# A change to a kernel

A Trainium2 kernel in raw Bass. Each change is traced through the code before it is run; then its result is given, and at the end why.

## The inputs

From the reference program:

~~~python
kernel_name = 'mk_adj_preln_d1_adj_r2_1bf779'
_drawn_inputs = setup_inputs
def setup_inputs(seed: int=0):
    np.random.seed(seed)
    _w = jnp.asarray
    def _rec_inputs():
        import jax
        import jax.numpy as jnp
        _gk = jax.random.key(seed)
        x = 0.0002141 + 1 * jax.random.normal(jax.random.fold_in(_gk, 1), (128, 64, 384), jnp.float32)
        _a = jax.random.bernoulli(jax.random.fold_in(_gk, 2), 0.125, (128, 64, 64))
        _a = jnp.logical_or(_a, jnp.swapaxes(_a, -1, -2))
        _a = jnp.logical_or(_a, jnp.eye(64, dtype=bool))
        adj = _a.astype(jnp.int32)
        return (x, adj)
    x, adj = _rec_inputs()
    def _L0_gnn_setup():
        import jax, jax.numpy as jnp
        import numpy as np
        B, S, HID, DEP, DS, NTYPES = (8, 128, 384, 64, 384, 45)
        NEG = -1000000000.0
        key = jax.random.key(seed)
        ks = jax.random.split(key, 10)
        sc = lambda fan_in: 1.0 / np.sqrt(fan_in)
        return {'h': jax.random.normal(ks[0], (B, S, HID), dtype=jnp.float32), 'dep_type_matrix': jax.random.randint(ks[1], (B, S, S), 0, NTYPES), 'dep_emb_table': jax.random.normal(ks[2], (NTYPES, DEP), dtype=jnp.float32), 'W1_w': jax.random.normal(ks[3], (HID + DEP, DS), dtype=jnp.float32) * sc(HID + DEP), 'W1_b': jnp.zeros((DS,), dtype=jnp.float32), 'W2_w': jax.random.normal(ks[4], (HID + DEP, DS), dtype=jnp.float32) * sc(HID + DEP), 'W2_b': jnp.zeros((DS,), dtype=jnp.float32), 'gcn_w': jax.random.normal(ks[5], (HID, HID), dtype=jnp.float32) * sc(HID), 'gcn_b': jnp.zeros((HID,), dtype=jnp.float32), 'Wo_w': jax.random.normal(ks[6], (DS, HID), dtype=jnp.float32) * sc(DS), 'Wo_b': jnp.zeros((HID,), dtype=jnp.float32)}
    _L0_gnn_all = _L0_gnn_setup()
    _L0_gnn_in = {k: v for k, v in _L0_gnn_all.items() if k in ('dep_emb_table', 'W1_w', 'W1_b', 'W2_w', 'W2_b', 'gcn_w', 'gcn_b', 'Wo_w', 'Wo_b')}
    del _L0_gnn_all
    return {'x': x, 'adj': adj, 'L0_gnn_dep_emb_table': _L0_gnn_in['dep_emb_table'], 'L0_gnn_W1_w': _L0_gnn_in['W1_w'], 'L0_gnn_W1_b': _L0_gnn_in['W1_b'], 'L0_gnn_W2_w': _L0_gnn_in['W2_w'], 'L0_gnn_W2_b': _L0_gnn_in['W2_b'], 'L0_gnn_gcn_w': _L0_gnn_in['gcn_w'], 'L0_gnn_gcn_b': _L0_gnn_in['gcn_b'], 'L0_gnn_Wo_w': _L0_gnn_in['Wo_w'], 'L0_gnn_Wo_b': _L0_gnn_in['Wo_b']}
def setup_inputs(seed=0):
    import zlib
    import numpy as np
    out = dict(_drawn_inputs(seed))
    spreads = {'L0_gnn_W1_b': (0.0, 0.1),
     'L0_gnn_W2_b': (0.0, 0.1),
     'L0_gnn_gcn_b': (0.0, 0.1),
     'L0_gnn_Wo_b': (0.0, 0.1)}
    factors = {}
    for name, (base, spread) in spreads.items():
        noise = np.random.default_rng([zlib.crc32(name.encode()), seed]).standard_normal(out[name].shape)
        drawn = base * np.exp(spread * noise) if base else spread * noise
        out[name] = jnp.asarray(drawn.astype(out[name].dtype))
    for name, factor in factors.items():
        out[name] = (out[name] * factor).astype(out[name].dtype)
    return out
~~~

## The kernel

This version passes the check below. Parts that the changes do not touch are left out, as marked.

~~~python
import concourse.bass as bass
from concourse import mybir
from contextlib import ExitStack
def gnn_layer_program(nc, x, adj, emb, W1, b1, W2, b2, gcn_w, gcn_b, Wo, bo, out):
    f32, f16, i32 = mybir.dt.float32, mybir.dt.float16, mybir.dt.int32
    ALU, ACT, AX = mybir.AluOpType, mybir.ActivationFunctionType, mybir.AxisListType
    ABSMAX, MAX = bass.bass_isa.ReduceOp.absmax, bass.bass_isa.ReduceOp.max
    P = 128
    GRAPHS, S, D = x.shape
    NT, DE = emb.shape
    DC = D // P
    KT = 4
    GT = P // S
    N = KT * P
    NSUP = GRAPHS * S // N
    EDGE = 1
    EPS = 1e-5
    HIDDEN = -1e30
    H_SCALE = 2.0 ** 10
    W_TOP = 2.0 ** 13
    PROJ = 2.0 ** -18
    A_SCALE = 2.0 ** 14
    Z_DOWN = 2.0 ** -14
    Y_SCALE = H_SCALE * PROJ
    S_SCALE = Y_SCALE * H_SCALE
    TINY = 2.0 ** -40
    EXP_MASK = 0x7F800000
    EXP_FLIP = 254 << 23
    COEF_STEPS = 20
    TYPED = range(EDGE + 1, NT)
    x_rows = x.rearrange("(s k g) i d -> s (g i) k d", s=NSUP, k=KT, g=GT)
    out_rows = out.rearrange("(s k g) i d -> s (g i) k d", s=NSUP, k=KT, g=GT)
    adj_rows = adj.rearrange("(t g) i j -> (g i) t j", g=GT)
    ctx = ExitStack()
    with ctx:
        def sb(name, shape, dt=f32):
            return ctx.enter_context(nc.sbuf_tensor(name, shape, dt))
        def sem(name):
            return ctx.enter_context(nc.semaphore(name))
        w1_dep = sb("w1_dep", [DE, D])
        w2_dep = sb("w2_dep", [DE, D])
        e_col = sb("e_col", [DE, 1])
        b1_col = sb("b1_col", [P, DC])
        b2_col = sb("b2_col", [P, DC])
        p_col = sb("p_col", [P, DC])
        q_col = sb("q_col", [P, DC])
        pq_col = sb("pq_col", [P, DC])
        pair_vec = sb("pair_vec", [P, 2, DC])
        pq_all = sb("pq_all", [P, 1])
        gcn_raw = sb("gcn_raw", [P, DC, D + 1])
        wo_raw = sb("wo_raw", [P, DC, D])
        bo_all = sb("bo_all", [P, 1, D])
        ident = sb("ident", [P, P])
        ones = sb("ones", [P, P])
        peak_part = sb("peak_part", [P, DC + 3])
        peak_all = sb("peak_all", [P, DC + 3])
        peak = sb("peak", [P, 3])
        peak_bits = sb("peak_bits", [P, 3], i32)
        top_type = sb("top_type", [P, 1])
        top_all = sb("top_all", [P, 1])
        has_types = sb("has_types", [P, 1], i32)
        flip_bits = sb("flip_bits", [P, 3], i32)
        unscale = sb("unscale", [P, 3])
        scale = sb("scale", [P, 3])
# ... lines 65 to 69 left out
        pair_bias = sb("pair_bias", [P, DC])
# ... lines 71 to 78 left out
        x_all = sb("x_all", [P, NSUP, KT, D])
        adj_all = sb("adj_all", [P, NSUP * KT, S], i32)[:, :, :]
        bias_all = adj_all.bitcast(f32)
        w1_raw, w2_raw, w1T, w2T = (x_all[:, NSUP - 4 + n, 0:DC, :] for n in range(4))
        m_raw = w1_raw
        stats6 = sb("stats6", [P, KT, 6])
        var_d = sb("var_d", [P, KT])[:, :]
# ... lines 86 to 89 left out
        const_all = sb("const_all", [P, len(const_values), KT])
# ... lines 91 to 96 left out
        g32 = sb("g32", [P, DC, N])
        g_hi = sb("g_hi", [P, DC, N], f16)
        g_lo = sb("g_lo", [P, DC, N], f16)
# ... lines 100 to 102 left out
        edge_bias = sb("edge_bias", [P, KT, P])
# ... lines 104 to 121 left out
        ty_term = ty_misc[:, DC * P + KT * S:DC * P + 2 * KT * S].rearrange("p (k j) -> p k j", k=KT)
# ... lines 123 to 136 left out
        bank = [ctx.enter_context(nc.psum_tensor(f"bank{i}", [P, 512], f32)) for i in range(8)]
        G_BANK, Z_BANK, HG_BANK, T_BANK, O_BANK = (0, 1, 2), (3, 4, 5), (0, 1, 2, 3), (4, 5, 0), (1, 2, 3, 4)
        score_bank, attT_bank = bank[6], bank[7]
        names = """w1_loaded w2_loaded dep_loaded gcn_loaded wo_loaded bo_loaded adj_loaded adj0_loaded x_loaded
            ident_zeroed ident_made ones_made cross_hidden w_transposed w_copied
            pq_projected pq_biased pq_multiplied m_done vectors_done m_copied vectors_copied
            weight_peaks m_peaks weight_peaks_all m_peaks_all scale_step weight_scales_ready m_scale_ready
# ... lines 144 to 149 left out
            ty_emb_loaded ty_pe_setup ty_dve_setup ty_free ty_loaded ty_stats_ready ty_coef_ready ty_h_ready
            ty_t_done ty_hT_ready ty_rows_done ty_rows_ready ty_staged ty_column_done ty_dve_step ty_equal_done ty_term_done ty_added row_ready""".split()
        sems = {n: sem(n) for n in names}
        (w1_loaded, w2_loaded, dep_loaded, gcn_loaded, wo_loaded, bo_loaded, adj_loaded, adj0_loaded, x_loaded,
         ident_zeroed, ident_made, ones_made, cross_hidden, w_transposed, w_copied, pq_projected, pq_biased,
         pq_multiplied, m_done, vectors_done, m_copied, vectors_copied, weight_peaks, m_peaks,
         weight_peaks_all, m_peaks_all, scale_step, weight_scales_ready, m_scale_ready, m_high, m_split,
# ... lines 157 to 165 left out
        LAST = NSUP - 1
        SC_M, SC_WO, SC_GCN = 0, 1, 2
        def typed(eng):
            eng.wait_ge(types_known, 1)
            return eng.If(eng.value_load(has_types[0:1, 0:1], min_val=0, max_val=1))
        @block.sync
        def _(sp):
            def load_x(s):
                sp.dma_start(x_all[:, s, :, :], x_rows[s, :, :, :]).then_inc(x_loaded, 16)
            def store_out(s):
                sp.wait_ge(o_added, KT * (s + 1))
                sp.dma_start(out_rows[s, :, :, :], x_all[:, s, :, :]).then_inc(stored, 16)
            sp.dma_start(w1_raw, W1[0:D, :].rearrange("(c p) e -> p c e", p=P)).then_inc(w1_loaded, 16)
            load_x(0)
            for s in range(1, 4):
                sp.wait_ge(x_loaded, 16 * s)
                load_x(s)
            with typed(sp):
                sp.dma_start(ty_emb[:, :], emb).then_inc(ty_emb_loaded, 16)
                with sp.Fori(0, NSUP) as s:
                    sp.wait_ge(ty_free, s + 1)
                    sp.dma_start(ty_x, x_rows[s, :, :, :]).then_inc(ty_loaded, 16)
                    sp.dma_start(ty_types, adj_rows[:, bass.ds(KT * s, KT), :]).then_inc(ty_loaded, 16)
                sp.wait_ge(ty_free, NSUP + 1)
            with sp.Fori(0, NSUP - 4) as s:
                sp.wait_ge(x_loaded, 16 * (s + 4))
                load_x(s + 4)
                store_out(s)
            with sp.Fori(NSUP - 4, LAST) as s:
                store_out(s)
            for k in range(KT):
                sp.wait_ge(o_added, KT * LAST + k + 1)
                sp.dma_start(out_rows[LAST, :, k, :], x_all[:, LAST, k, :]).then_inc(stored, 16)
            sp.wait_ge(stored, 16 * (LAST + KT))
        @block.gpsimd
        def _(pool):
            nc.gpsimd.memset(ident[:, :], 0.0).then_inc(ident_zeroed, 1)
            nc.gpsimd.memset(ones[:, :], 1.0).then_inc(ones_made, 1)
            nc.gpsimd.memset(edge_bias[:, :, :], 2 * HIDDEN).then_inc(cross_hidden, 1)
            pool.wait_ge(ident_zeroed, 1)
            nc.gpsimd.affine_select(out=ident[:, :], in_=ident[:, :], compare_op=ALU.not_equal, fill=1.0,
                                    base=0, pattern=[[-1, P]], channel_multiplier=1).then_inc(ident_made, 1)
# ... lines 208 to 234 left out
            def main_coefficients(s):
                pool.wait_ge(stats_ready, s + 1)
                if not isinstance(s, int) or s >= 1:
                    pool.wait_ge(h_ready, s)
                coefficients(s, stats6, ln_mul, ln_add, coef_ready)
            def edge_masks(s):
                for g in range(GT):
                    rows = slice(g * S, (g + 1) * S)
                    nc.gpsimd.tensor_tensor(edge_bias[rows, :, g * S:(g + 1) * S],
                                            bias_all[rows, bass.ds(KT * s, KT), :],
                                            ones[rows, 0:S].unsqueeze(1).broadcast_to([S, KT, S]),
                                            ALU.mult).then_inc(edge_ready, 1)
                pool.wait_ge(edge_ready, GT * (s + 1))
            for n, value in enumerate(const_values.values()):
                ins = nc.gpsimd.memset(const_all[:, n, :], value)
            ins.then_inc(consts_made, 1)
            pool.wait_ge(consts_made, 1)
            pool.wait_ge(ones_made, 1)
            pool.wait_ge(cross_hidden, 1)
            main_coefficients(0)
            pool.wait_ge(weight_peaks, 1)
            nc.gpsimd.partition_all_reduce(peak_all[:, DC + 2:DC + 3], peak_part[:, DC + 2:DC + 3], P,
                                           ABSMAX).then_inc(weight_peaks_all, 1)
            pool.wait_ge(top_types, 1)
            nc.gpsimd.partition_all_reduce(top_all[:, :], top_type[:, :], P, MAX).then_inc(top_types_all, 1)
            nc.gpsimd.tensor_scalar(bias_all[:, :, :], adj_all[:, :, :], 0.0, HIDDEN,
                                    ALU.is_equal, ALU.mult).then_inc(bias_made, 1)
            pool.wait_ge(m_peaks, DC + 2)
            nc.gpsimd.partition_all_reduce(peak_all[:, 0:DC + 2], peak_part[:, 0:DC + 2], P,
                                           ABSMAX).then_inc(m_peaks_all, 1)
            main_coefficients(1)
            pool.wait_ge(bias_made, 1)
            with typed(pool):
                with pool.Fori(0, NSUP) as s:
                    pool.wait_ge(ty_stats_ready, s + 1)
                    coefficients(s, ty_stats6, ty_ln_mul, ty_ln_add, ty_coef_ready)
                pool.wait_ge(ty_free, NSUP + 1)
            pool.wait_ge(coef_ready, 2 * COEF_STEPS)
            edge_masks(0)
            pool.wait_ge(bo_loaded, 16)
            def iteration(s, prev=True, cur=True, nxt=True, nxt2=True):
                if cur:
                    for c in range(DC):
                        pool.wait_ge(g_high, DC * s + c + 1)
                        nc.gpsimd.tensor_tensor(g_lo[:, c, :], g32[:, c, :], g_hi[:, c, :],
                                                ALU.subtract).then_inc(g_split, 1)
                if prev:
                    for c in range(DC):
                        pool.wait_ge(z_high, DC * (s - 1) + c + 1)
                        nc.gpsimd.tensor_tensor(z_lo[:, c, :], z32[:, c, :], z_hi[:, c, :],
                                                ALU.subtract).then_inc(z_split, 1)
                if nxt2:
                    main_coefficients(s + 2)
                if cur:
                    pool.wait_ge(h_ready, s + 1)
                    nc.gpsimd.tensor_tensor(x_all[:, s, :, :], x_all[:, s, :, :],
                                            bo_all[:, :, :].broadcast_to([P, KT, D]),
                                            ALU.add).then_inc(x_biased, 1)
                if nxt:
                    pool.wait_ge(scored, KT * (s + 1))
                    pool.wait_ge(x_biased, s + 1)
                    edge_masks(s + 1)
# ... lines 297 to 303 left out
        @block.scalar
        def _(act):
            act.dma_start(w2_raw, W2[0:D, :].rearrange("(c p) e -> p c e", p=P)).then_inc(w2_loaded, 16)
            act.dma_start(w1_dep[:, :], W1[D:D + DE, :]).then_inc(dep_loaded, 16)
            act.dma_start(w2_dep[:, :], W2[D:D + DE, :]).then_inc(dep_loaded, 16)
            act.dma_start(e_col[:, :], emb[EDGE, :].rearrange("(k o) -> k o", o=1)).then_inc(dep_loaded, 16)
            act.dma_start(b1_col[:, :], b1.rearrange("(c p) -> p c", p=P),
                          allow_slow_non_contiguous=True).then_inc(dep_loaded, 16)
            act.dma_start(b2_col[:, :], b2.rearrange("(c p) -> p c", p=P),
                          allow_slow_non_contiguous=True).then_inc(dep_loaded, 16)
            act.dma_start(gcn_raw[:, :, 0:D], gcn_w.rearrange("(c p) e -> p c e", p=P)).then_inc(gcn_loaded, 16)
            act.dma_start(gcn_raw[:, :, D:D + 1], gcn_b.rearrange("(c p o) -> p c o", p=P, o=1),
                          allow_slow_non_contiguous=True).then_inc(gcn_loaded, 16)
            act.dma_start(adj_all, adj_rows).then_inc(adj_loaded, 16)
            act.dma_start(wo_raw[:, :, :], Wo.rearrange("(c p) e -> p c e", p=P)).then_inc(wo_loaded, 16)
            act.dma_start(bo_all[:, 0, :], bo.partition_broadcast(P)).then_inc(bo_loaded, 16)
            act.wait_ge(ones_made, 1)
            nc.scalar.activation(warm[:, :], ones[:, 0:1], ACT.Exp)
            def normalise(s):
                act.wait_ge(coef_ready, COEF_STEPS * (s + 1))
                if not isinstance(s, int) or s >= 1:
                    act.wait_ge(t_done, DC * s)
                for k in range(KT):
                    ins = nc.scalar.activation(h_tok[:, k, :], x_all[:, s, k, :], ACT.Relu,
                                               bias=ln_add[:, k:k + 1], scale=ln_mul[:, k:k + 1])
                ins.then_inc(h_ready, 1)
# ... lines 330 to 332 left out
                for c in range(DC):
                    act.wait_ge(t_done, DC * s + c + 1)
                    nc.scalar.activation(hT_hi[:, c, :], bank[T_BANK[c]][:, :], ACT.Copy).then_inc(t_high, 1)
            def hg_high_part(s, k):
                act.wait_ge(hg_done, KT * s + k + 1)
                nc.scalar.activation(hg_hi[:, k, :], bank[HG_BANK[k]][:, 0:D], ACT.Copy,
                                     scale=PROJ).then_inc(hg_high, 1)
# ... lines 340 to 345 left out
                                 scale=scale[:, SC_GCN:SC_GCN + 1]).then_inc(gw_high, 1)
            for c in range(DC):
                act.wait_ge(m_done, c + 1)
                nc.scalar.activation(m_raw[:, c, :], bank[c][:, 0:D], ACT.Copy).then_inc(m_copied, 1)
            transposed_high(0)
            act.wait_ge(m_scale_ready, 1)
            for c in range(DC):
# ... lines 353 to 355 left out
                                 scale=scale[:, SC_M:SC_M + 1]).then_inc(gw_high, 1)
            for k in range(KT):
                hg_high_part(0, k)
            normalise(1)
            nc.scalar.activation(wo_hi[:, :, :], wo_raw[:, :, :], ACT.Copy,
                                 scale=scale[:, SC_WO:SC_WO + 1]).then_inc(wo_high, 1)
            with typed(act):
# ... lines 363 to 368 left out
                act.wait_ge(ty_free, NSUP + 1)
            def iteration(s, prev=True, prev2=True, cur=True, nxt=True, nxt2=True):
                for c in range(DC):
                    if cur:
                        act.wait_ge(g_done, DC * s + c + 1)
                        if prev:
                            act.wait_ge(g_split, DC * (s - 1) + c + 1)
                        nc.scalar.activation(g32[:, c, :], bank[G_BANK[c]][:, :], ACT.Identity,
                                             bias=pair_bias[:, c:c + 1], scale=PROJ).then_inc(g_copied, 1)
                    if c == 0 and prev:
                        act.wait_ge(attT_done, s)
                        if prev2:
# ... lines 381 to 412 left out
        def _(dve):
            def statistics(s):
                dve.wait_ge(x_loaded, 16 * (s + 1))
                if not isinstance(s, int) or s >= 1:
                    dve.wait_ge(coef_ready, COEF_STEPS * s)
                for k in range(KT):
                    ins = nc.vector.bn_stats(stats6[:, k, :], x_all[:, s, k, :])
                ins.then_inc(stats_ready, 1)
            def transposed_low(s):
                for c in range(DC):
                    dve.wait_ge(t_high, DC * s + c + 1)
                    nc.vector.tensor_tensor(hT_lo[:, c, :], bank[T_BANK[c]][:, :], hT_hi[:, c, :],
                                            ALU.subtract).then_inc(t_split, 1)
            def magnitude(col, tensor, axis, counted):
                nc.vector.tensor_reduce(peak_part[:, col:col + 1], tensor, axis, ALU.max,
                                        apply_absolute_value=True).then_inc(counted, 1)
# ... lines 429 to 441 left out
            def low_part(low, raw, high, col):
                return nc.vector.scalar_tensor_tensor(low, raw, scale[:, col:col + 1], high,
                                                      ALU.mult, ALU.subtract)
            statistics(0)
            for c in range(DC):
                dve.wait_ge(w_transposed, DC + c + 1)
                nc.vector.tensor_copy(w2T[:, c, :], bank[3 + c][:, 0:D]).then_inc(w_copied, 1)
            dve.wait_ge(pq_projected, 1)
            nc.vector.tensor_tensor(p_col[:, :], bank[7][:, 0:DC], b1_col[:, :], ALU.add).then_inc(pq_biased, 1)
            nc.vector.tensor_tensor(q_col[:, :], bank[7][:, DC:2 * DC], b2_col[:, :], ALU.add).then_inc(pq_biased, 1)
            dve.wait_ge(pq_biased, 2)
            nc.vector.tensor_tensor(pq_col[:, :], p_col[:, :], q_col[:, :], ALU.mult).then_inc(pq_multiplied, 1)
            dve.wait_ge(gcn_loaded, 32)
            magnitude(DC + 2, gcn_raw[:, :, :], AX.XY, weight_peaks)
            dve.wait_ge(weight_peaks_all, 1)
            nc.vector.tensor_scalar(peak[:, SC_GCN:SC_GCN + 1], peak_all[:, DC + 2:DC + 3], TINY, None,
                                    ALU.max).then_inc(scale_step, 1)
            scales(SC_GCN, SC_GCN + 1, 1)
            nc.vector.tensor_scalar(gcn_bias[:, :], gcn_raw[:, :, D], scale[:, SC_GCN:SC_GCN + 1], Y_SCALE,
                                    ALU.mult, ALU.mult).then_inc(weight_scales_ready, 1)
            dve.wait_ge(adj_loaded, 16)
            nc.vector.tensor_reduce(top_type[:, 0:1], adj_all, AX.XY, ALU.max).then_inc(top_types, 1)
            dve.wait_ge(gw_high, 1)
            low_part(gw_lo[:, :, 0:D], gcn_raw[:, :, 0:D], gw_hi[:, :, 0:D], SC_GCN).then_inc(gw_split, 1)
            dve.wait_ge(wo_loaded, 16)
            magnitude(DC + 1, wo_raw[:, :, :], AX.XY, m_peaks)
            for c in range(DC):
                dve.wait_ge(m_copied, c + 1)
                magnitude(c, m_raw[:, c, :], AX.X, m_peaks)
            dve.wait_ge(vectors_done, 1)
            nc.vector.tensor_copy(pair_vec[:, :, :],
                                  bank[6][:, 0:2 * DC].rearrange("p (n c) -> p n c", n=2)).then_inc(vectors_copied, 1)
            nc.vector.tensor_copy(pq_all[:, :], bank[6][:, 2 * DC:2 * DC + 1]).then_inc(vectors_copied, 1)
            dve.wait_ge(vectors_copied, 2)
            magnitude(DC, pair_vec[:, :, :], AX.XY, m_peaks)
            transposed_low(0)
# ... lines 478 to 499 left out
                low_part(m_lo[:, c, :], m_raw[:, c, :], m_hi[:, c, :], SC_M).then_inc(m_split, 1)
            dve.wait_ge(gw_high, 2)
            low_part(gw_lo[:, :, D], pair_vec[:, 1, :], gw_hi[:, :, D], SC_M).then_inc(gw_vector, 1)
            dve.wait_ge(top_types_all, 1)
            nc.vector.tensor_scalar(has_types[:, :], top_all[:, 0:1], float(EDGE), None,
                                    ALU.is_gt).then_inc(types_known, 1)
            def hg_low_part(s, k):
                dve.wait_ge(hg_high, KT * s + k + 1)
                nc.vector.scalar_tensor_tensor(hg_lo[:, k, :], bank[HG_BANK[k]][:, 0:D], PROJ,
                                               hg_hi[:, k, :], ALU.mult, ALU.subtract).then_inc(hg_split, 1)
            for k in range(KT):
                hg_low_part(0, k)
            statistics(1)
            dve.wait_ge(wo_high, 1)
            low_part(wo_lo[:, :, :], wo_raw[:, :, :], wo_hi[:, :, :], SC_WO).then_inc(wo_split, 1)
            with typed(dve):
                dve.wait_ge(ty_pe_setup, 1)
# ... lines 517 to 545 left out
                with dve.Fori(0, NSUP) as s:
# ... lines 547 to 559 left out
                    with dve.Fori(TYPED.start, TYPED.stop) as t:
# ... lines 561 to 574 left out
                                    ty_equal[rows, k, :], ALU.add, ALU.mult).then_inc(ty_term_done, 1)
                        dve.wait_ge(ty_term_done, GT * KT * (n + 1))
                        here = bias_all[:, bass.ds(KT * s, KT), :]
                        nc.vector.tensor_tensor(here, here, ty_term, ALU.add).then_inc(ty_added, 1)
                        dve.wait_ge(ty_added, n + 1)
                    nc.vector.sem_inc(ty_free, 1)
            def iteration(s, prev=True, prev2=True, cur=True, nxt=True, nxt2=True):
                for c in range(DC):
                    if cur:
                        dve.wait_ge(g_copied, DC * s + c + 1)
                        if prev and c == 0:
                            dve.wait_ge(s_done, s)
                        nc.vector.tensor_copy(g_hi[:, c, :], g32[:, c, :]).then_inc(g_high, 1)
                    if c == 0 and prev:
                        dve.wait_ge(attT_high, s)
                        nc.vector.scalar_tensor_tensor(attT_lo[:, :], attT_bank[:, :], A_SCALE, attT_hi[:, :],
# ... lines 591 to 648 left out
        def _(pe):
# ... lines 650 to 654 left out
                    nc.tensor.matmul(dst, lh, rl, start=False, stop=False)
                    last = nc.tensor.matmul(dst, ll, rh, start=False, stop=(c == chunks - 1))
                return last
            pe.wait_ge(ident_made, 1)
            for n, raw, loaded in ((0, w1_raw, w1_loaded), (DC, w2_raw, w2_loaded)):
                pe.wait_ge(loaded, 16)
                for c in range(DC):
                    for d in range(DC):
                        last = nc.tensor.transpose(bank[n + c][:, d * P:(d + 1) * P],
                                                   raw[:, d, c * P:(c + 1) * P], ident[:, :])
                    last.then_inc(w_transposed, 1)
            pe.wait_ge(dep_loaded, 16 * 5)
            for n, dep in ((0, w1_dep), (DC, w2_dep)):
                for c in range(DC):
                    last = nc.tensor.matmul(bank[7][:, n + c:n + c + 1], dep[:, c * P:(c + 1) * P],
                                            e_col[:, :], start=True, stop=True)
            last.then_inc(pq_projected, 1)
            pe.wait_ge(w_copied, 2 * DC)
            for d in range(DC):
                for c in range(DC):
                    last = nc.tensor.matmul(bank[d][:, 0:D], w1T[:, c, d * P:(d + 1) * P], w2T[:, c, :],
                                            start=(c == 0), stop=(c == DC - 1))
                last.then_inc(m_done, 1)
            pe.wait_ge(pq_multiplied, 1)
            pe.wait_ge(ones_made, 1)
            for n, (wT, col) in enumerate(((w2T, p_col), (w1T, q_col))):
                for d in range(DC):
                    at = n * DC + d
                    for c in range(DC):
                        nc.tensor.matmul(bank[6][:, at:at + 1], wT[:, c, d * P:(d + 1) * P], col[:, c:c + 1],
                                         start=(c == 0), stop=(c == DC - 1))
            for c in range(DC):
                last = nc.tensor.matmul(bank[6][:, 2 * DC:2 * DC + 1], ones[:, :], pq_col[:, c:c + 1],
                                        start=(c == 0), stop=(c == DC - 1))
            last.then_inc(vectors_done, 1)
            def transposes(s, prev=True):
# ... lines 691 to 707 left out
            def g_chunk(c):
                split_product(bank[G_BANK[c]][:, :],
                              lambda d: (m_hi[:, d, c * P:(c + 1) * P], m_lo[:, d, c * P:(c + 1) * P]),
                              lambda d: (hT_hi[:, d, :], hT_lo[:, d, :])).then_inc(g_done, 1)
# ... lines 712 to 717 left out
                split_product(bank[HG_BANK[k]][:, 0:D],
                              lambda d: (hT_hi[:, d, rows], hT_lo[:, d, rows]),
                              lambda d: (gw_hi[:, d, 0:D], gw_lo[:, d, 0:D])).then_inc(hg_done, 1)
            with typed(pe):
                pe.wait_ge(ty_emb_loaded, 16)
                nc.tensor.transpose(bank[4][0:DE, 0:NT], ty_emb[:, :], ident[0:NT, 0:NT]).then_inc(ty_pe_setup, 1)
                pe.wait_ge(ty_dve_setup, 1)
# ... lines 725 to 758 left out
                                                    start=(c == 0), stop=(c == DC - 1))
                        last.then_inc(ty_column_done, 1)
                pe.wait_ge(ty_free, NSUP + 1)
            for c in range(DC):
                pe.wait_ge(m_split, DC)
                pe.wait_ge(hg_split, c + 1)
                g_chunk(c)
            pe.wait_ge(gw_vector, 1)
            for k in range(KT):
                rows = slice(k * P, (k + 1) * P)
# ... lines 769 to 835 left out
_INS = ['x', 'adj', 'L0_gnn_dep_emb_table', 'L0_gnn_W1_w', 'L0_gnn_W1_b', 'L0_gnn_W2_w', 'L0_gnn_W2_b',
        'L0_gnn_gcn_w', 'L0_gnn_gcn_b', 'L0_gnn_Wo_w', 'L0_gnn_Wo_b']
def kernel(**inputs):
# ... lines 839 to 844 left out
    for name in _INS:
        a = _np.ascontiguousarray(inputs[name])
        arrays[f"in_{name}_dram"] = a
        args.append(nc.dram_tensor(f"in_{name}_dram", a.shape, _mybir.dt.from_np(a.dtype), kind="ExternalInput").ap())
    shape = inputs['x'].shape
    args.append(nc.dram_tensor("out_0_dram", shape, _mybir.dt.float32, kind="ExternalOutput").ap())
# ... lines 851 to 854 left out
~~~

## The check

Each version is built for the chip and then run in the instruction-level simulator with its race detector on. The run must end, and the outputs must be finite and agree with the reference within bounds. A version can fail by a data race, a semaphore race, a deadlock, NaN or inf, wrong values, a read of memory that it has not written, or a refusal by the build. The simulator fills memory that was never written with NaN and refuses most reads of bytes that still belong to an earlier tile. The race detector takes semaphore waits and drains, with what follows from them, as order. Queue order serves between TensorE's matmuls and transposes, except in the row-tile case below; on another engine it does not order a compute instruction's write after an earlier compute instruction's read, whatever the distance. It also counts as data races, when nothing orders them, two engines on one PSUM bank and 32-partition quadrant, reads included; two matmuls from different row tiles of one tiling mode into one bank and quadrant; and two Pool instructions in which different Q7 cores both read or both write the same 16 partitions, the cores being counted from each operand's start partition. A wait on an engine's compute instruction covers its earlier compute instructions. Most reads of SBUF or PSUM bytes last written under another tensor's name are refused, padding included.

## Change 1, to the kernel above

~~~diff
--- before.py
+++ after.py
@@ -12,10 +12,11 @@
     KT = 4
     GT = P // S
     N = KT * P
+    HALF = GRAPHS // GT // 2
     NSUP = GRAPHS * S // N
     EDGE = 1
     EPS = 1e-5
-    HIDDEN = -1e30
+    HIDDEN = 2.0 ** 100
     H_SCALE = 2.0 ** 10
     W_TOP = 2.0 ** 13
     PROJ = 2.0 ** -18
@@ -43,8 +44,8 @@
         b1_col = sb("b1_col", [P, DC])
         b2_col = sb("b2_col", [P, DC])
         p_col = sb("p_col", [P, DC])
-        q_col = sb("q_col", [P, DC])
         pq_col = sb("pq_col", [P, DC])
+        hidden = sb("hidden", [P, S])
         pair_vec = sb("pair_vec", [P, 2, DC])
         pq_all = sb("pq_all", [P, 1])
         gcn_raw = sb("gcn_raw", [P, DC, D + 1])
@@ -56,8 +57,9 @@
         peak_all = sb("peak_all", [P, DC + 3])
         peak = sb("peak", [P, 3])
         peak_bits = sb("peak_bits", [P, 3], i32)
-        top_type = sb("top_type", [P, 1])
-        top_all = sb("top_all", [P, 1])
+        top_type = sb("top_type", [P, 2])
+        top_all = sb("top_all", [P, 2])
+        top_one = sb("top_one", [P, 1])
         has_types = sb("has_types", [P, 1], i32)
         flip_bits = sb("flip_bits", [P, 3], i32)
         unscale = sb("unscale", [P, 3])
@@ -79,7 +81,8 @@
         x_all = sb("x_all", [P, NSUP, KT, D])
         adj_all = sb("adj_all", [P, NSUP * KT, S], i32)[:, :, :]
         bias_all = adj_all.bitcast(f32)
-        w1_raw, w2_raw, w1T, w2T = (x_all[:, NSUP - 4 + n, 0:DC, :] for n in range(4))
+        w1_raw, w2_raw, w1T = (x_all[:, NSUP - 4 + n, 0:DC, :] for n in range(3))
+        w2T = x_all[:, NSUP - 1, :, :].rearrange("p k d -> p (k d)").rearrange("p (c n) -> p c n", c=DC)
         m_raw = w1_raw
         stats6 = sb("stats6", [P, KT, 6])
         var_d = sb("var_d", [P, KT])[:, :]
@@ -137,7 +140,7 @@
         bank = [ctx.enter_context(nc.psum_tensor(f"bank{i}", [P, 512], f32)) for i in range(8)]
         G_BANK, Z_BANK, HG_BANK, T_BANK, O_BANK = (0, 1, 2), (3, 4, 5), (0, 1, 2, 3), (4, 5, 0), (1, 2, 3, 4)
         score_bank, attT_bank = bank[6], bank[7]
-        names = """w1_loaded w2_loaded dep_loaded gcn_loaded wo_loaded bo_loaded adj_loaded adj0_loaded x_loaded
+        names = """w1_loaded w2_loaded dep_loaded gcn_loaded wo_loaded bo_loaded adj_loaded adj_rest_loaded b_loaded gcn_b_loaded x_loaded
             ident_zeroed ident_made ones_made cross_hidden w_transposed w_copied
             pq_projected pq_biased pq_multiplied m_done vectors_done m_copied vectors_copied
             weight_peaks m_peaks weight_peaks_all m_peaks_all scale_step weight_scales_ready m_scale_ready
@@ -150,7 +153,7 @@
             ty_emb_loaded ty_pe_setup ty_dve_setup ty_free ty_loaded ty_stats_ready ty_coef_ready ty_h_ready
             ty_t_done ty_hT_ready ty_rows_done ty_rows_ready ty_staged ty_column_done ty_dve_step ty_equal_done ty_term_done ty_added row_ready""".split()
         sems = {n: sem(n) for n in names}
-        (w1_loaded, w2_loaded, dep_loaded, gcn_loaded, wo_loaded, bo_loaded, adj_loaded, adj0_loaded, x_loaded,
+        (w1_loaded, w2_loaded, dep_loaded, gcn_loaded, wo_loaded, bo_loaded, adj_loaded, adj_rest_loaded, b_loaded, gcn_b_loaded, x_loaded,
          ident_zeroed, ident_made, ones_made, cross_hidden, w_transposed, w_copied, pq_projected, pq_biased,
          pq_multiplied, m_done, vectors_done, m_copied, vectors_copied, weight_peaks, m_peaks,
          weight_peaks_all, m_peaks_all, scale_step, weight_scales_ready, m_scale_ready, m_high, m_split,
@@ -176,6 +179,7 @@
                 sp.wait_ge(o_added, KT * (s + 1))
                 sp.dma_start(out_rows[s, :, :, :], x_all[:, s, :, :]).then_inc(stored, 16)
             sp.dma_start(w1_raw, W1[0:D, :].rearrange("(c p) e -> p c e", p=P)).then_inc(w1_loaded, 16)
+            sp.dma_start(gcn_raw[:, :, 0:D], gcn_w.rearrange("(c p) e -> p c e", p=P)).then_inc(gcn_loaded, 16)
             load_x(0)
             for s in range(1, 4):
                 sp.wait_ge(x_loaded, 16 * s)
@@ -200,8 +204,11 @@
         @block.gpsimd
         def _(pool):
             nc.gpsimd.memset(ident[:, :], 0.0).then_inc(ident_zeroed, 1)
+            pool.dma_start(e_col[:, :], emb[EDGE, :].rearrange("(k o) -> k o", o=1)).then_inc(dep_loaded, 16)
+            pool.dma_start(w1_dep[:, :], W1[D:D + DE, :]).then_inc(dep_loaded, 16)
+            pool.dma_start(w2_dep[:, :], W2[D:D + DE, :]).then_inc(dep_loaded, 16)
             nc.gpsimd.memset(ones[:, :], 1.0).then_inc(ones_made, 1)
-            nc.gpsimd.memset(edge_bias[:, :, :], 2 * HIDDEN).then_inc(cross_hidden, 1)
+            nc.gpsimd.memset(edge_bias[:, :, :], -2 * HIDDEN).then_inc(cross_hidden, 1)
             pool.wait_ge(ident_zeroed, 1)
             nc.gpsimd.affine_select(out=ident[:, :], in_=ident[:, :], compare_op=ALU.not_equal, fill=1.0,
                                     base=0, pattern=[[-1, P]], channel_multiplier=1).then_inc(ident_made, 1)
@@ -242,42 +249,52 @@
                     rows = slice(g * S, (g + 1) * S)
                     nc.gpsimd.tensor_tensor(edge_bias[rows, :, g * S:(g + 1) * S],
                                             bias_all[rows, bass.ds(KT * s, KT), :],
-                                            ones[rows, 0:S].unsqueeze(1).broadcast_to([S, KT, S]),
+                                            hidden[rows, :].unsqueeze(1).broadcast_to([S, KT, S]),
                                             ALU.mult).then_inc(edge_ready, 1)
                 pool.wait_ge(edge_ready, GT * (s + 1))
+            pool.dma_start(b1_col[:, :], b1.rearrange("(c p) -> p c", p=P),
+                           allow_slow_non_contiguous=True).then_inc(b_loaded, 16)
+            pool.dma_start(b2_col[:, :], b2.rearrange("(c p) -> p c", p=P),
+                           allow_slow_non_contiguous=True).then_inc(b_loaded, 16)
+            pool.dma_start(gcn_raw[:, :, D:D + 1], gcn_b.rearrange("(c p o) -> p c o", p=P, o=1),
+                           allow_slow_non_contiguous=True).then_inc(gcn_b_loaded, 16)
+            pool.dma_start(bo_all[:, 0, :], bo.partition_broadcast(P)).then_inc(bo_loaded, 16)
+            def g_low_parts(s):
+                for c in range(DC):
+                    pool.wait_ge(g_high, DC * s + c + 1)
+                    nc.gpsimd.tensor_tensor(g_lo[:, c, :], g32[:, c, :], g_hi[:, c, :],
+                                            ALU.subtract).then_inc(g_split, 1)
             for n, value in enumerate(const_values.values()):
-                ins = nc.gpsimd.memset(const_all[:, n, :], value)
+                nc.gpsimd.memset(const_all[:, n, :], value)
+            ins = nc.gpsimd.memset(hidden[:, :], HIDDEN)
             ins.then_inc(consts_made, 1)
             pool.wait_ge(consts_made, 1)
-            pool.wait_ge(ones_made, 1)
             pool.wait_ge(cross_hidden, 1)
-            main_coefficients(0)
             pool.wait_ge(weight_peaks, 1)
             nc.gpsimd.partition_all_reduce(peak_all[:, DC + 2:DC + 3], peak_part[:, DC + 2:DC + 3], P,
                                            ABSMAX).then_inc(weight_peaks_all, 1)
-            pool.wait_ge(top_types, 1)
-            nc.gpsimd.partition_all_reduce(top_all[:, :], top_type[:, :], P, MAX).then_inc(top_types_all, 1)
-            nc.gpsimd.tensor_scalar(bias_all[:, :, :], adj_all[:, :, :], 0.0, HIDDEN,
-                                    ALU.is_equal, ALU.mult).then_inc(bias_made, 1)
+            main_coefficients(0)
             pool.wait_ge(m_peaks, DC + 2)
             nc.gpsimd.partition_all_reduce(peak_all[:, 0:DC + 2], peak_part[:, 0:DC + 2], P,
                                            ABSMAX).then_inc(m_peaks_all, 1)
+            pool.wait_ge(top_types, 2)
+            nc.gpsimd.partition_all_reduce(top_all[:, :], top_type[:, :], P, MAX).then_inc(top_types_all, 1)
+            nc.gpsimd.tensor_scalar(bias_all[:, :, :], adj_all[:, :, :], 1.0, -1.0,
+                                    ALU.min, ALU.add).then_inc(bias_made, 1)
             main_coefficients(1)
             pool.wait_ge(bias_made, 1)
+            g_low_parts(0)
             with typed(pool):
                 with pool.Fori(0, NSUP) as s:
                     pool.wait_ge(ty_stats_ready, s + 1)
                     coefficients(s, ty_stats6, ty_ln_mul, ty_ln_add, ty_coef_ready)
                 pool.wait_ge(ty_free, NSUP + 1)
-            pool.wait_ge(coef_ready, 2 * COEF_STEPS)
+            pool.wait_ge(g_split, DC)
             edge_masks(0)
             pool.wait_ge(bo_loaded, 16)
             def iteration(s, prev=True, cur=True, nxt=True, nxt2=True):
-                if cur:
-                    for c in range(DC):
-                        pool.wait_ge(g_high, DC * s + c + 1)
-                        nc.gpsimd.tensor_tensor(g_lo[:, c, :], g32[:, c, :], g_hi[:, c, :],
-                                                ALU.subtract).then_inc(g_split, 1)
+                if cur and prev:
+                    g_low_parts(s)
                 if prev:
                     for c in range(DC):
                         pool.wait_ge(z_high, DC * (s - 1) + c + 1)
@@ -304,19 +321,9 @@
         @block.scalar
         def _(act):
             act.dma_start(w2_raw, W2[0:D, :].rearrange("(c p) e -> p c e", p=P)).then_inc(w2_loaded, 16)
-            act.dma_start(w1_dep[:, :], W1[D:D + DE, :]).then_inc(dep_loaded, 16)
-            act.dma_start(w2_dep[:, :], W2[D:D + DE, :]).then_inc(dep_loaded, 16)
-            act.dma_start(e_col[:, :], emb[EDGE, :].rearrange("(k o) -> k o", o=1)).then_inc(dep_loaded, 16)
-            act.dma_start(b1_col[:, :], b1.rearrange("(c p) -> p c", p=P),
-                          allow_slow_non_contiguous=True).then_inc(dep_loaded, 16)
-            act.dma_start(b2_col[:, :], b2.rearrange("(c p) -> p c", p=P),
-                          allow_slow_non_contiguous=True).then_inc(dep_loaded, 16)
-            act.dma_start(gcn_raw[:, :, 0:D], gcn_w.rearrange("(c p) e -> p c e", p=P)).then_inc(gcn_loaded, 16)
-            act.dma_start(gcn_raw[:, :, D:D + 1], gcn_b.rearrange("(c p o) -> p c o", p=P, o=1),
-                          allow_slow_non_contiguous=True).then_inc(gcn_loaded, 16)
-            act.dma_start(adj_all, adj_rows).then_inc(adj_loaded, 16)
+            act.dma_start(adj_all[:, 0:HALF, :], adj_rows[:, 0:HALF, :]).then_inc(adj_loaded, 16)
             act.dma_start(wo_raw[:, :, :], Wo.rearrange("(c p) e -> p c e", p=P)).then_inc(wo_loaded, 16)
-            act.dma_start(bo_all[:, 0, :], bo.partition_broadcast(P)).then_inc(bo_loaded, 16)
+            act.dma_start(adj_all[:, HALF:, :], adj_rows[:, HALF:, :]).then_inc(adj_rest_loaded, 16)
             act.wait_ge(ones_made, 1)
             nc.scalar.activation(warm[:, :], ones[:, 0:1], ACT.Exp)
             def normalise(s):
@@ -333,6 +340,10 @@
                 for c in range(DC):
                     act.wait_ge(t_done, DC * s + c + 1)
                     nc.scalar.activation(hT_hi[:, c, :], bank[T_BANK[c]][:, :], ACT.Copy).then_inc(t_high, 1)
+            def g_chunk_out(s, c):
+                act.wait_ge(g_done, DC * s + c + 1)
+                nc.scalar.activation(g32[:, c, :], bank[G_BANK[c]][:, :], ACT.Identity,
+                                     bias=pair_bias[:, c:c + 1], scale=PROJ).then_inc(g_copied, 1)
             def hg_high_part(s, k):
                 act.wait_ge(hg_done, KT * s + k + 1)
                 nc.scalar.activation(hg_hi[:, k, :], bank[HG_BANK[k]][:, 0:D], ACT.Copy,
@@ -346,7 +357,8 @@
                                  scale=scale[:, SC_GCN:SC_GCN + 1]).then_inc(gw_high, 1)
             for c in range(DC):
                 act.wait_ge(m_done, c + 1)
-                nc.scalar.activation(m_raw[:, c, :], bank[c][:, 0:D], ACT.Copy).then_inc(m_copied, 1)
+                nc.scalar.activation(m_raw[:, c, :], bank[c][:, 0:D], ACT.Copy)
+                nc.scalar.activation(pair_vec[:, 1, c:c + 1], bank[c][:, D:D + 1], ACT.Copy).then_inc(m_copied, 1)
             transposed_high(0)
             act.wait_ge(m_scale_ready, 1)
             for c in range(DC):
@@ -356,6 +368,8 @@
                                  scale=scale[:, SC_M:SC_M + 1]).then_inc(gw_high, 1)
             for k in range(KT):
                 hg_high_part(0, k)
+            for c in range(DC):
+                g_chunk_out(0, c)
             normalise(1)
             nc.scalar.activation(wo_hi[:, :, :], wo_raw[:, :, :], ACT.Copy,
                                  scale=scale[:, SC_WO:SC_WO + 1]).then_inc(wo_high, 1)
@@ -369,12 +383,9 @@
                 act.wait_ge(ty_free, NSUP + 1)
             def iteration(s, prev=True, prev2=True, cur=True, nxt=True, nxt2=True):
                 for c in range(DC):
-                    if cur:
-                        act.wait_ge(g_done, DC * s + c + 1)
-                        if prev:
-                            act.wait_ge(g_split, DC * (s - 1) + c + 1)
-                        nc.scalar.activation(g32[:, c, :], bank[G_BANK[c]][:, :], ACT.Identity,
-                                             bias=pair_bias[:, c:c + 1], scale=PROJ).then_inc(g_copied, 1)
+                    if cur and prev:
+                        act.wait_ge(g_split, DC * (s - 1) + c + 1)
+                        g_chunk_out(s, c)
                     if c == 0 and prev:
                         act.wait_ge(attT_done, s)
                         if prev2:
@@ -442,17 +453,20 @@
             def low_part(low, raw, high, col):
                 return nc.vector.scalar_tensor_tensor(low, raw, scale[:, col:col + 1], high,
                                                       ALU.mult, ALU.subtract)
+            dve.wait_ge(pq_projected, 1)
+            dve.wait_ge(b_loaded, 32)
+            q_col = w2T[:, :, D]
+            nc.vector.tensor_tensor(p_col[:, :], bank[7][:, 0:DC], b1_col[:, :], ALU.add).then_inc(pq_biased, 1)
+            nc.vector.tensor_tensor(q_col, bank[7][:, DC:2 * DC], b2_col[:, :], ALU.add).then_inc(pq_biased, 1)
+            dve.wait_ge(pq_biased, 2)
+            nc.vector.tensor_tensor(pq_col[:, :], p_col[:, :], q_col, ALU.mult).then_inc(pq_multiplied, 1)
+            for c in range(DC):
+                dve.wait_ge(w_transposed, DC + c + 1)
+                nc.vector.tensor_copy(w2T[:, c, 0:D], bank[3 + c][:, 0:D]).then_inc(w_copied, 1)
+            dve.wait_ge(gcn_loaded, 16)
+            dve.wait_ge(gcn_b_loaded, 16)
+            magnitude(DC + 2, gcn_raw[:, :, :], AX.XY, weight_peaks)
             statistics(0)
-            for c in range(DC):
-                dve.wait_ge(w_transposed, DC + c + 1)
-                nc.vector.tensor_copy(w2T[:, c, :], bank[3 + c][:, 0:D]).then_inc(w_copied, 1)
-            dve.wait_ge(pq_projected, 1)
-            nc.vector.tensor_tensor(p_col[:, :], bank[7][:, 0:DC], b1_col[:, :], ALU.add).then_inc(pq_biased, 1)
-            nc.vector.tensor_tensor(q_col[:, :], bank[7][:, DC:2 * DC], b2_col[:, :], ALU.add).then_inc(pq_biased, 1)
-            dve.wait_ge(pq_biased, 2)
-            nc.vector.tensor_tensor(pq_col[:, :], p_col[:, :], q_col[:, :], ALU.mult).then_inc(pq_multiplied, 1)
-            dve.wait_ge(gcn_loaded, 32)
-            magnitude(DC + 2, gcn_raw[:, :, :], AX.XY, weight_peaks)
             dve.wait_ge(weight_peaks_all, 1)
             nc.vector.tensor_scalar(peak[:, SC_GCN:SC_GCN + 1], peak_all[:, DC + 2:DC + 3], TINY, None,
                                     ALU.max).then_inc(scale_step, 1)
@@ -460,18 +474,17 @@
             nc.vector.tensor_scalar(gcn_bias[:, :], gcn_raw[:, :, D], scale[:, SC_GCN:SC_GCN + 1], Y_SCALE,
                                     ALU.mult, ALU.mult).then_inc(weight_scales_ready, 1)
             dve.wait_ge(adj_loaded, 16)
-            nc.vector.tensor_reduce(top_type[:, 0:1], adj_all, AX.XY, ALU.max).then_inc(top_types, 1)
+            nc.vector.tensor_reduce(top_type[:, 0:1], adj_all[:, 0:HALF, :], AX.XY, ALU.max).then_inc(top_types, 1)
+            dve.wait_ge(wo_loaded, 16)
+            magnitude(DC + 1, wo_raw[:, :, :], AX.XY, m_peaks)
             dve.wait_ge(gw_high, 1)
             low_part(gw_lo[:, :, 0:D], gcn_raw[:, :, 0:D], gw_hi[:, :, 0:D], SC_GCN).then_inc(gw_split, 1)
-            dve.wait_ge(wo_loaded, 16)
-            magnitude(DC + 1, wo_raw[:, :, :], AX.XY, m_peaks)
             for c in range(DC):
                 dve.wait_ge(m_copied, c + 1)
                 magnitude(c, m_raw[:, c, :], AX.X, m_peaks)
             dve.wait_ge(vectors_done, 1)
-            nc.vector.tensor_copy(pair_vec[:, :, :],
-                                  bank[6][:, 0:2 * DC].rearrange("p (n c) -> p n c", n=2)).then_inc(vectors_copied, 1)
-            nc.vector.tensor_copy(pq_all[:, :], bank[6][:, 2 * DC:2 * DC + 1]).then_inc(vectors_copied, 1)
+            nc.vector.tensor_copy(pair_vec[:, 0, :], bank[6][:, 0:DC]).then_inc(vectors_copied, 1)
+            nc.vector.tensor_copy(pq_all[:, :], bank[6][:, DC:DC + 1]).then_inc(vectors_copied, 1)
             dve.wait_ge(vectors_copied, 2)
             magnitude(DC, pair_vec[:, :, :], AX.XY, m_peaks)
             transposed_low(0)
@@ -500,16 +513,25 @@
                 low_part(m_lo[:, c, :], m_raw[:, c, :], m_hi[:, c, :], SC_M).then_inc(m_split, 1)
             dve.wait_ge(gw_high, 2)
             low_part(gw_lo[:, :, D], pair_vec[:, 1, :], gw_hi[:, :, D], SC_M).then_inc(gw_vector, 1)
-            dve.wait_ge(top_types_all, 1)
-            nc.vector.tensor_scalar(has_types[:, :], top_all[:, 0:1], float(EDGE), None,
-                                    ALU.is_gt).then_inc(types_known, 1)
+            dve.wait_ge(adj_rest_loaded, 16)
+            nc.vector.tensor_reduce(top_type[:, 1:2], adj_all[:, HALF:, :], AX.XY, ALU.max).then_inc(top_types, 1)
             def hg_low_part(s, k):
                 dve.wait_ge(hg_high, KT * s + k + 1)
                 nc.vector.scalar_tensor_tensor(hg_lo[:, k, :], bank[HG_BANK[k]][:, 0:D], PROJ,
                                                hg_hi[:, k, :], ALU.mult, ALU.subtract).then_inc(hg_split, 1)
+            def g_high_part(s, c):
+                dve.wait_ge(g_copied, DC * s + c + 1)
+                nc.vector.tensor_copy(g_hi[:, c, :], g32[:, c, :]).then_inc(g_high, 1)
             for k in range(KT):
                 hg_low_part(0, k)
             statistics(1)
+            dve.wait_ge(top_types_all, 1)
+            nc.vector.tensor_reduce(top_one[:, :], top_all[:, :], AX.X, ALU.max).then_inc(top_types, 1)
+            dve.wait_ge(top_types, 3)
+            nc.vector.tensor_scalar(has_types[:, :], top_one[:, :], float(EDGE), None,
+                                    ALU.is_gt).then_inc(types_known, 1)
+            for c in range(DC):
+                g_high_part(0, c)
             dve.wait_ge(wo_high, 1)
             low_part(wo_lo[:, :, :], wo_raw[:, :, :], wo_hi[:, :, :], SC_WO).then_inc(wo_split, 1)
             with typed(dve):
@@ -575,16 +597,16 @@
                                     ty_equal[rows, k, :], ALU.add, ALU.mult).then_inc(ty_term_done, 1)
                         dve.wait_ge(ty_term_done, GT * KT * (n + 1))
                         here = bias_all[:, bass.ds(KT * s, KT), :]
-                        nc.vector.tensor_tensor(here, here, ty_term, ALU.add).then_inc(ty_added, 1)
+                        nc.vector.scalar_tensor_tensor(here, ty_term, 1.0 / HIDDEN, here,
+                                                       ALU.mult, ALU.add).then_inc(ty_added, 1)
                         dve.wait_ge(ty_added, n + 1)
                     nc.vector.sem_inc(ty_free, 1)
             def iteration(s, prev=True, prev2=True, cur=True, nxt=True, nxt2=True):
                 for c in range(DC):
-                    if cur:
-                        dve.wait_ge(g_copied, DC * s + c + 1)
-                        if prev and c == 0:
+                    if cur and prev:
+                        if c == 0:
                             dve.wait_ge(s_done, s)
-                        nc.vector.tensor_copy(g_hi[:, c, :], g32[:, c, :]).then_inc(g_high, 1)
+                        g_high_part(s, c)
                     if c == 0 and prev:
                         dve.wait_ge(attT_high, s)
                         nc.vector.scalar_tensor_tensor(attT_lo[:, :], attT_bank[:, :], A_SCALE, attT_hi[:, :],
@@ -655,6 +677,12 @@
                     nc.tensor.matmul(dst, lh, rl, start=False, stop=False)
                     last = nc.tensor.matmul(dst, ll, rh, start=False, stop=(c == chunks - 1))
                 return last
+            pe.wait_ge(dep_loaded, 16 * 3)
+            for n, dep in ((0, w1_dep), (DC, w2_dep)):
+                for c in range(DC):
+                    last = nc.tensor.matmul(bank[7][:, n + c:n + c + 1], dep[:, c * P:(c + 1) * P],
+                                            e_col[:, :], start=True, stop=True)
+            last.then_inc(pq_projected, 1)
             pe.wait_ge(ident_made, 1)
             for n, raw, loaded in ((0, w1_raw, w1_loaded), (DC, w2_raw, w2_loaded)):
                 pe.wait_ge(loaded, 16)
@@ -663,28 +691,21 @@
                         last = nc.tensor.transpose(bank[n + c][:, d * P:(d + 1) * P],
                                                    raw[:, d, c * P:(c + 1) * P], ident[:, :])
                     last.then_inc(w_transposed, 1)
-            pe.wait_ge(dep_loaded, 16 * 5)
-            for n, dep in ((0, w1_dep), (DC, w2_dep)):
-                for c in range(DC):
-                    last = nc.tensor.matmul(bank[7][:, n + c:n + c + 1], dep[:, c * P:(c + 1) * P],
-                                            e_col[:, :], start=True, stop=True)
-            last.then_inc(pq_projected, 1)
+            pe.wait_ge(pq_biased, 2)
             pe.wait_ge(w_copied, 2 * DC)
             for d in range(DC):
                 for c in range(DC):
-                    last = nc.tensor.matmul(bank[d][:, 0:D], w1T[:, c, d * P:(d + 1) * P], w2T[:, c, :],
+                    last = nc.tensor.matmul(bank[d][:, 0:D + 1], w1T[:, c, d * P:(d + 1) * P], w2T[:, c, 0:D + 1],
                                             start=(c == 0), stop=(c == DC - 1))
                 last.then_inc(m_done, 1)
             pe.wait_ge(pq_multiplied, 1)
             pe.wait_ge(ones_made, 1)
-            for n, (wT, col) in enumerate(((w2T, p_col), (w1T, q_col))):
-                for d in range(DC):
-                    at = n * DC + d
-                    for c in range(DC):
-                        nc.tensor.matmul(bank[6][:, at:at + 1], wT[:, c, d * P:(d + 1) * P], col[:, c:c + 1],
-                                         start=(c == 0), stop=(c == DC - 1))
-            for c in range(DC):
-                last = nc.tensor.matmul(bank[6][:, 2 * DC:2 * DC + 1], ones[:, :], pq_col[:, c:c + 1],
+            for d in range(DC):
+                for c in range(DC):
+                    nc.tensor.matmul(bank[6][:, d:d + 1], w2T[:, c, d * P:(d + 1) * P], p_col[:, c:c + 1],
+                                     start=(c == 0), stop=(c == DC - 1))
+            for c in range(DC):
+                last = nc.tensor.matmul(bank[6][:, DC:DC + 1], ones[:, :], pq_col[:, c:c + 1],
                                         start=(c == 0), stop=(c == DC - 1))
             last.then_inc(vectors_done, 1)
             def transposes(s, prev=True):
@@ -718,6 +739,10 @@
                 split_product(bank[HG_BANK[k]][:, 0:D],
                               lambda d: (hT_hi[:, d, rows], hT_lo[:, d, rows]),
                               lambda d: (gw_hi[:, d, 0:D], gw_lo[:, d, 0:D])).then_inc(hg_done, 1)
+            for c in range(DC):
+                pe.wait_ge(m_split, DC)
+                pe.wait_ge(hg_split, c + 1)
+                g_chunk(c)
             with typed(pe):
                 pe.wait_ge(ty_emb_loaded, 16)
                 nc.tensor.transpose(bank[4][0:DE, 0:NT], ty_emb[:, :], ident[0:NT, 0:NT]).then_inc(ty_pe_setup, 1)
@@ -759,10 +784,6 @@
                                                     start=(c == 0), stop=(c == DC - 1))
                         last.then_inc(ty_column_done, 1)
                 pe.wait_ge(ty_free, NSUP + 1)
-            for c in range(DC):
-                pe.wait_ge(m_split, DC)
-                pe.wait_ge(hg_split, c + 1)
-                g_chunk(c)
             pe.wait_ge(gw_vector, 1)
             for k in range(KT):
                 rows = slice(k * P, (k + 1) * P)
~~~

### Trace

1. Hunks in diff order.
   - Constants: `HALF` = 128 // 2 // 2 = 32; `HIDDEN` becomes +2^100.
   - SBUF: `q_col` dropped; `hidden` [P,64] and `top_one` added; `top_type`, `top_all` widened to two columns.
   - `w2T` becomes slot 15 of `x_all` viewed as [P,3,512].
   - Semaphores: `adj0_loaded` dropped; `adj_rest_loaded`, `b_loaded`, `gcn_b_loaded` added.
   - SP: issues the `gcn_w` load.
   - Pool: takes the small DMAs, reorders its setup, builds masks with `hidden`, does `g_low_parts(0)` before `typed`.
   - ACT: splits the adjacency load, copies the 385th column to `pair_vec`, does `g_chunk_out(0, c)` early.
   - DVE: reorders the projections, reduces types in two halves, does `g_high_part(0, c)` early, changes the typed addition.
   - PE: projections first, 385-column M product, vectors in bank 6 columns 0..3, `g_chunk` before `typed`.

2. Shapes. S=64, D=384, DC=3, KT=4, NSUP=16. Slot 15 holds 4·384 = 1536 = 3·512 words, so `w2T[:, c, 0:D]` occupies words 512c..512c+383, and column D is word 512c+384. The copy and `q_col` are disjoint. `q_col = w2T[:, :, D]` is [P,3] with step 512, on dim 0 partitions. The other matrices sit in slots 12, 13, 14; early `load_x` touches 0..3. Slot 15 is reloaded only at s=11, after `store_out(10)`, long past setup. No overlap.

3. Does the 385-column product read an unwritten column? DVE writes `q_col` with `pq_biased`, and PE has `pe.wait_ge(pq_biased, 2)` and `pe.wait_ge(w_copied, 2 * DC)`. Columns 385..511 are never read. The output `bank[d][:, 0:D + 1]` is 385 fp32 = 1540 bytes, within the 2 KiB bank that the Trainium skill (PSUM) allows one matmul. Column D is sum over c of w1T[c,d]ᵀ·q, exactly the removed `(w1T, q_col)` product. Within each bank there is one group, start at c=0, so no bits of a second open group are cleared.

4. `pair_vec`. ACT writes `pair_vec[:, 1, c]` and increments `m_copied`, which covers the preceding `m_raw` copy too. DVE waits for `m_copied` 1, 2, 3 before reading, and writes `pair_vec[:, 0, :]` itself, with its read behind `vectors_copied` 2. Bank 6 column DC holds pq, read as `bank[6][:, DC:DC + 1]`. The groups there are sequential and closed. ACT reading banks 0..2 while PE fills bank 6 touches different banks.

5. Projections. `dep_loaded` gets three increments of 16, and PE waits for 48. Bank 7 is written first, then read by DVE after `pq_projected`; w transposes use banks 0..5. `b_loaded` 32 means both biases landed. DVE reads `q_col` after `pq_biased` 2, on its own wait. Partial DMA counts cannot meet these waits, since each equals the full total.

6. The gcn load. SP writes columns 0:D, Pool column D; DVE waits for `gcn_loaded` 16 and `gcn_b_loaded` 16 before `magnitude(DC + 2, ...)`, and `weight_scales_ready` follows that. The wait in front of ACT's `gw_hi` is among left-out lines; its printed scale input depends on DVE's scales.

7. Setup deadlock? Pool now waits for `weight_peaks` before `main_coefficients(0)`. DVE reaches `weight_peaks` needing only DMAs, `pq_projected` and `w_transposed`, none needing Pool coefficients. It then does `statistics(0)` before `weight_peaks_all`. Pool supplies that reduction, then the coefficients. DVE's `gw_high`, `m_copied` and `vectors_done` need ACT and PE, fed by `coef_ready` 20 and `pq_biased`. `m_peaks` reaches 1+3+1 = 5, releasing Pool. The chain advances.

8. Types. DVE's increments of `top_types` are 1 after half 0, 2 after half 1. Pool waits for 2, reduces both columns, then overwrites `bias_all` in place; both DVE reads, and through them both adjacency DMAs, are before it. DVE reaches the second reduction before `top_types_all`, so Pool is not starved: hg work needs `m_peaks_all`, issued earlier. The third increment comes only after `top_types_all`, so it cannot satisfy Pool's wait for 2 early. `top_one` is read after `top_types` 3.

9. Mask values. `min(adj, 1) - 1` gives -1 for 0 and 0 for 1; times 2^100 that is -2^100 or 0. Cross-graph entries stay at -2^101, finite in fp32. The old values were -1e30 and -2e30, so the sign and order agree. In the typed branch, `ty_term · 2^-100 + here` is rescaled by 2^100, exact scaling for normal values; adjacency here is 0/1, so `has_types` is 0 and that branch is skipped. Any use of `HIDDEN` in unprinted lines is unseen.

10. `hidden` and Pool cores. The last setup memset is `hidden`, carrying `consts_made`; waiting on it covers the earlier memsets, `ones` included. The removed `coef_ready` wait stood before `edge_masks(0)`, whose rows 64:128 start at another partition, hence count different cores. Does a full-partition Pool operation overlap it now? `pool.wait_ge(g_split, DC)` follows the three `g_low_parts(0)` subtractions and covers them and the Pool compute before them. The closing `edge_ready` wait still guards what follows.

11. Early G chunk, s=0. PE waits for `m_split` 3 and `hg_split` c+1 before writing G bank c. HG banks are 0..3; `hg_split` c+1 follows DVE's read of bank c, which followed ACT's read through `hg_high`. ACT reads `pair_bias` after `g_done`, earlier than before. Its writer is unprinted; if DVE writes it in the left-out lines before the m split, `hg_split` covers it, because every DVE line from `gw_vector` to `hg_low_part` is printed. The removed ordering by `types_known` is thus replaced.

12. Cycle around it: ACT does `hg_high` for 4, then `g_copied` 1..3, then `normalise(1)`. DVE finishes hg, `statistics(1)`, types, then `g_high` 1..3. Pool does `main_coefficients(1)` (needs `stats_ready` 2 and `h_ready` 1) before `g_low_parts(0)`. `normalise(1)` needs `coef_ready` 40, already produced. Nothing waits backwards.

13. Iterations. At s=0, with `prev` false, G work is skipped on ACT, DVE and Pool alike, since done above; counts are 3 each. At s=1, ACT waits for `g_split` c+1, then `g_done` 4..6; DVE waits for `s_done` 1 before overwriting `g_hi`; Pool's `g_lo` follows `g_high` 4..6. At s=15 the same holds with 46..48. On the drain trip `cur` is false and no G work is issued. The iteration call list is partly left out.

14. Space grows by roughly 256 bytes per partition; a total cannot be formed. The three added semaphores replace one; names and unpacking keep the same order.

15. Weighing: no fault was found on printed lines. The riskiest new access is ACT's early read of `pair_bias` and G banks, closed by `pe.wait_ge(hg_split, c + 1)` followed by `g_done`. The remaining doubt is in unprinted waits and uses of `HIDDEN`. A pass is forecast.

Verdict before the run: it passes the check (chance of passing: 85 in 100).

### Result

The version passed the check.

## Why change 1 passed

A near version failed with a data race:

~~~text
RaceCondition: Serialization hazard (Pool instruction with Q7 core 4 reading SBUF partitions 64-79 then Pool instruction with Q7 core 0 reading SBUF partitions 64-79): the earlier instruction is Pool instruction #73 and engine Pool is only synchronized with Pool instructions through #70 when the current instruction issues; two Q7 cores both reading, or both writing, the same 16 SBUF partitions at the same time can corrupt data and hang the Pool engine (seen on trn2 hardware). Make the Pool engine wait for the earlier instruction's completion before it issues the current one.
Earlier instruction:
[cut]
~~~

From that version to this one:

~~~diff
--- before.py
+++ after.py
@@ -290,5 +290,5 @@
                     coefficients(s, ty_stats6, ty_ln_mul, ty_ln_add, ty_coef_ready)
                 pool.wait_ge(ty_free, NSUP + 1)
-            pool.wait_ge(coef_ready, 2 * COEF_STEPS)
+            pool.wait_ge(g_split, DC)
             edge_masks(0)
             pool.wait_ge(bo_loaded, 16)
~~~

The change moves `g_low_parts(0)` ahead of `edge_masks(0)` on Pool. The subtractions read `g32` and `g_hi` from partition 0, so by operand start core 4 serves partitions 64-79. `edge_masks(0)` also reads `bias_all[rows, ...]` and `hidden[rows, :]` at rows 64:128, where core 0 serves 64-79. The message states the deciding rule: two Q7 cores both reading the same 16 partitions, with no wait for the earlier instruction's completion, is a hazard. The GPSIMD page supports the ground of it: consecutive Pool instructions are not a barrier between cores.

`pool.wait_ge(g_split, DC)` closes it: each subtraction increments `g_split`, so a value of 3 means all three are complete.

The near version kept `pool.wait_ge(coef_ready, 2 * COEF_STEPS)` there. That counts coefficient steps issued before the subtractions, so it says nothing about them. Its message fits: Pool was synchronized only through #70 while the earlier instruction was #73, three later, which matches the three subtractions. That #73 is the third subtraction and the later one the rows 64:128 mask is likely; the operands are cut from the message. In the kernel before the change, `edge_masks(0)` followed the coefficients with no subtraction between, so the old wait sufficed.

On a chip. No chip run of this version is shown, and a pass in the simulator leaves that open.

The trace in hindsight. Step 10 decided it: it asked about a full-partition Pool operation before the masks and closed it with `pool.wait_ge(g_split, DC)`.

Step 14 holds: three added semaphores replace one, and before any padding `hidden` adds 256 bytes, while the 12 for `top_one` and the two added columns offset the 12 of the dropped `q_col`. Step 12's "already produced" is not shown: no printed line puts `main_coefficients(1)` before ACT reaches `normalise(1)`; what holds is that no printed wait makes Pool need later ACT work to produce it. Step 9's "adjacency here is 0/1, so `has_types` is 0" holds for the printed inputs, so the typed addition was not run.

Step 15 named the early `pair_bias` and G-bank read as riskiest; the near run shows the Pool wait was the tighter place. Steps 6, 9, 11 and 13 rested partly on left-out lines: the `gw_hi` wait, uses of `HIDDEN`, the writer of `pair_bias`, the iteration calls. The pass settles these for the simulator, typed branch apart.

To carry over. When a full-partition Pool instruction is moved ahead of one whose operands start at partition 64, check that a wait or an explicit drain of Pool between them covers the completion of the moved instruction, as a wait that counts it or a later Pool compute instruction does, and not only that of earlier work.
